# A change to a kernel

A Trainium2 kernel in Tile. Each change is traced through the code before it is run; then its result is given, and at the end why.

## The inputs

The reference program's inputs, by name, type and shape:

~~~text
x: float32 [4, 128, 64, 64]
L0_conv_pe: float32 [4096, 128]
L0_conv_norm_g: float32 [128]
L0_conv_norm_b: float32 [128]
L0_conv_conv1_w: float32 [128, 1, 3, 3]
L0_conv_conv1_b: float32 [128]
L0_conv_ca1_w: float32 [32, 128]
L0_conv_ca2_w: float32 [128, 32]
L0_conv_conv2_w: float32 [128, 1, 3, 3]
L0_conv_conv2_b: float32 [128]
L0_conv_head_w: float32 [1, 128]
L0_conv_head_b: float32 [1]
L0_conv_in_proj_w: float32 [512, 128]
L0_conv_conv1d_w: float32 [256, 4]
L0_conv_conv1d_b: float32 [256]
L0_conv_x_proj_w: float32 [40, 256]
L0_conv_dt_proj_w: float32 [256, 8]
L0_conv_dt_proj_b: float32 [256]
L0_conv_A_log: float32 [256, 16]
L0_conv_D: float32 [256]
L0_conv_out_proj_w: float32 [128, 256]
L1_attn_W_in: float32 [128, 512]
L1_attn_W_delta: float32 [256, 256]
L1_attn_W_B: float32 [256, 256]
L1_attn_W_C: float32 [256, 256]
L1_attn_W_out: float32 [256, 128]
L1_attn_A: float32 [256, 256]
L1_attn_D: float32 [256]
L1_ffn_sigma: float32 [16]
L1_ffn_phi: float32 [4096, 16]
L1_ffn_M_u: float32 [4, 3, 128, 128]
L1_ffn_M_phi_plus: float32 [4, 16, 128, 128]
L1_ffn_M_phi_minus: float32 [4, 16, 128, 128]
L1_ffn_log_weights: float32 [4]
L1_ffn_gumbel: float32 [4]
~~~

## The kernel

This version passes the check below. Parts that the changes do not touch are left out, as marked.

~~~python
from contextlib import ExitStack
import concourse.bass as bass
import concourse.tile as tile
from concourse import mybir
from concourse.masks import make_identity
from concourse._compat import with_exitstack
F32 = mybir.dt.float32
AF = mybir.ActivationFunctionType
ALU = mybir.AluOpType
PSUM = bass.MemoryType.PSUM
DRAM = bass.MemoryType.DRAM
AX = mybir.AxisListType.X
NB = 4
# ... lines 14 to 20 stand in the diff
    sm = ctx.enter_context(tc.tile_pool(name="a_sm", bufs=2))
    pm = ctx.enter_context(tc.tile_pool(name="a_pm", bufs=6, space=PSUM))
    ps1 = ctx.enter_context(tc.tile_pool(name="a_p1", bufs=2, space=PSUM))
    def load(name, shape, src):
        t = cp.tile(shape, F32, name=name)
        nc.sync.dma_start(t, src)
        return t
    def column(name, src):
        return load(name, [src.shape[0], 1], src.unsqueeze(1))
    w1 = load("w1", [128, 9], w["conv1_w"])
    w2 = load("w2", [128, 9], w["conv2_w"])
# ... lines 32 to 54 left out
    before = cp.tile([128, 2, 256], F32, name="before")
# ... lines 56 to 72 left out
        ps = pm.tile([128, 8, 64], F32, tag="mm", name="conv")
        sum_ = sm.tile([128, 8, 64], F32, tag="conv", name="sum", bufs=3)
# ... lines 75 to 103 left out
        gs = ps1.tile([128, 1], F32, tag="one", name="gs")
# ... lines 105 to 108 left out
        gs = ps1.tile([128, 1], F32, tag="one", name="gs")
# ... lines 110 to 119 left out
        for oy in range(4):
# ... lines 121 to 132 left out
                tp = pm.tile([128, 4, 128], F32, tag="mm", name="tp")
# ... lines 134 to 153 left out
    def ordered(b, xg, x1, mvx, r1, m1):
# ... lines 155 to 173 left out
        hid = ps1.tile([32, 1], F32, tag="one", name="hid")
# ... lines 175 to 177 left out
        cap = ps1.tile([128, 1], F32, tag="one", name="cap")
# ... lines 179 to 195 left out
        sc = ps1.tile([128, 2, 16], F32, tag="one", name="sc")
# ... lines 197 to 206 left out
        nc.scalar.activation(s1, sc, AF.Sigmoid, bias=head_b)
# ... lines 208 to 215 left out
        row = ps1.tile([128, 2, 128], F32, tag="one", name="row")
# ... lines 217 to 222 left out
        perm = sm.tile([128, 2, 256], F32, tag="perm", name="perm")
        for h in range(2):
            more = sm.tile([128, 1], F32, tag="more", name="more")
            same = sm.tile([128, 1], F32, tag="same", name="same")
# ... lines 227 to 233 left out
            nc.vector.tensor_tensor(more, more, same, ALU.add)
            nc.vector.tensor_scalar(perm[:, h, :], index, more, None, ALU.is_equal)
        yield
        for h in range(2):
            tp = ps1.tile([128, 2, 128], F32, tag="one", name="tp1")
            for k in range(2):
                nc.tensor.transpose(tp[:, k, :], perm[:, k, bass.ts(h, 128)], ident)
            pt = sm.tile([128, 256], F32, tag="pt", name="pt")
            nc.vector.tensor_copy(pt, tp.rearrange("p k j -> p (k j)"))
            nc.sync.dma_start(permd[:, b, h, :], pt)
        yield
        xn = xp.tile([128, 3 + L], F32, tag="xs", name="xn")
# ... lines 246 to 252 stand in the diff
                        ps[:, i, :], x1[:, h, o + i, :], perm[:, h, :], start=h == 0, stop=h == 1
# ... lines 254 to 260 stand in the diff
        def go(self, n=1000):
            for _ in range(n):
                try:
                    next(self.pieces)
# ... lines 265 to 270 stand in the diff
        rest = Pieces(ordered(b, *first.result))
        first = Pieces(tokens(b + 1)) if b + 1 < NB else Pieces(iter(()))
        first.go(1)
        for _ in range(4):
            rest.go(2)
            next(matrices, None)
        first.go(1)
        rest.go(2)
        first.go(1)
# ... lines 280 to 305 stand in the diff
        return t
# ... lines 307 to 329 stand in the diff
    states = pa.tile([128, 2, 2, SUB], F32, name="states")
    def middle():
# ... lines 332 to 385 stand in the diff
        ps = middle()
        for i in range(PJ // 128):
            for k in range(2):
                nc.tensor.matmul(
                    ps[:, bass.ts(i, 128)], yg[:, k, bass.ts(i, 128)], ow[:, k, :], start=k == 0, stop=k == 1
                )
        yield "post"
        ot = sm.tile([128, PJ // 128, 128], F32, tag="ot", name="ot", bufs=2)
        nc.scalar.copy(ot, ps.rearrange("p (i c) -> p i c", c=128))
        rows = omd[b].rearrange("h r o c -> (h r o) c")[bass.ts(unit, PJ)]
        nc.sync.dma_start(rows.rearrange("(i p) c -> p i c", p=128), ot)
    def put_back(b):
        def image(t, h, oy):
            return t[b].rearrange("c (y oy x) -> c y oy x", oy=4, x=64)[:, bass.ts(h, 8), oy, :]
        def load(i):
            h, oy = divmod(i, 4)
            xs = sm.tile([128, 8, 64], F32, tag="xs", name="xs", bufs=2)
            nc.sync.dma_start(xs, image(x, h, oy))
# ... lines 404 to 410 stand in the diff
        for i in range(8):
# ... lines 412 to 423 stand in the diff
            dst = xs.rearrange("c py (px ox) -> c py px ox", ox=4)
            nc.vector.tensor_tensor(
                dst, dst, ps.rearrange("c (ox py px) -> c py px ox", ox=4, px=16), ALU.add
            )
            nc.sync.dma_start(image(x2, h, oy), xs)
    units = [(b, unit) for b in range(NB) for unit in range(L // PJ)]
    pairs = NS // 2
    per = PJ // SUB * pairs
# ... lines 432 to 444 stand in the diff
        bc = wk.tile([128, 2, 2, SUB], F32, tag="bc", name="bcb", bufs=8)
        src = ready[n][4][:, 2 * g : 2 * g + 2, bass.ts(i, SUB)]
        for q in range(2):
            nc.sync.dma_start(bc[:, q], src[q].partition_broadcast(128))
        return bc
    def carry(j):
        n, i, g = place(j)
        if units[n][1] or i:
            cols = bass.ds(2 * g, NS // 2)
            af = ready[n][3]
            nc.gpsimd.tensor_tensor(af[:, i, cols, :], af[:, i, cols, :], last[:, cols, :], ALU.mult)
    def spread(j, bc):
# ... lines 457 to 467 left out
    def lift(j):
        n, i, g = place(j)
        for a in range(2):
            for k in range(2):
                nc.scalar.activation(
                    factors[j % 2][:, a, k, 1:], ready[n][1][:, k, SUB * i + 1 : SUB * i + SUB], AF.Exp,
                    scale=an[:, k, 2 * g + a : 2 * g + a + 1],
                )
    def shared(j):
        n, i, g = place(j)
        return g in ((1, 3, 5), (1, 4))[i]
    def scan(j, v):
        n, i, g = place(j)
        flat = "p n k t -> p (n k t)"
        h = v if shared(j) else states
        nc.vector.tensor_tensor_scan(
            h.rearrange(flat), factors[j % 2].rearrange(flat), v.rearrange(flat), 0.0, ALU.mult, ALU.add
        )
# ... lines 486 to 492 stand in the diff
        engine = nc.gpsimd if mine else nc.vector
        engine.tensor_tensor(p, h, bc[:, 1].unsqueeze(2).broadcast_to((128, 2, 2, SUB)), ALU.mult)
        return p
    y = {}
    def add_up(j, p):
        n, i, g = place(j)
        if g == 0:
            y[n, i] = ps_.tile([128, 2, SUB], F32, tag="y", name="y")
        t = y[n, i]
        for a in range(2):
            nc.tensor.matmul(
                t.rearrange("p k t -> p (k t)"), ident, p[:, a].rearrange("p k t -> p (k t)"),
                start=g == 0 and a == 0, stop=False, skip_group_check=True,
            )
        if g == pairs - 1:
            for k in range(2):
                nc.tensor.matmul(
                    t[:, k, :], diag[:, k, :], ready[n][0][:, k, bass.ts(i, SUB)], start=False, stop=True,
                    skip_group_check=True,
                )
    def gated(j):
        n, i, g = place(j)
        if i == 0:
            ygs[n] = big.tile([128, 2, PJ], F32, tag="yg", name="yg")
        cols = bass.ts(i, SUB)
        nc.vector.tensor_tensor(ygs[n][:, :, cols], y.pop((n, i)), ready[n][0][:, 2:4, cols], ALU.mult)
        if i == PJ // SUB - 1:
            b, unit = units[n]
            behind.append(output(b, unit, ygs.pop(n)))
            if unit == L // PJ - 1 and b < NB - 1:
                behind.append(put_back(b))
    class Work:
        def __init__(self, pieces):
            self.pieces = pieces
# ... lines 527 to 534 stand in the diff
    def beside(j):
        nonlocal rear, holder
        if holder:
# ... lines 538 to 545 stand in the diff
            extra.append(Work(following))
        while fronts and fronts[0].kind is None:
            fronts.pop(0)
        if (rear is None or rear.kind is None) and behind:
            rear = Work(behind.pop(0))
        for work in (*fronts, rear, *extra):
            if work and work.kind == "free":
                work.next()
        for work in (*fronts, rear, *extra):
            if work and work.kind == "mm" and holder is None:
# ... lines 556 to 562 stand in the diff
            if (j + 3) % (pairs // 2) == 0:
                carry(j + 3)
            vs[j + 3] = spread(j + 3, bcs[j + 3])
# ... lines 566 to 583 stand in the diff
            add_up(j - 1, prods.pop(j - 1))
        beside(j)
    add_up(steps - 1, prods.pop(steps - 1))
    gated(steps - 1)
    while holder or extra[0].kind or rear and rear.kind or behind:
        beside(steps)
TS = 512
NCH = L // TS
NT = TS // 128
GD = 8
VD = 4
NQ = 5
NK = 16
# ... lines 597 to 603 stand in the diff
    nc.sync.dma_start(gb, gumbel.partition_broadcast(128))
    sig = cp.tile([128, NK], F32, name="sig")
    nc.sync.dma_start(sig, sigma.partition_broadcast(128))
    nc.vector.tensor_tensor(lw, lw, gb, ALU.add)
    top = cp.tile([128, 1], F32, name="top")
    nc.vector.tensor_reduce(top, lw, AX, ALU.max)
    nc.vector.tensor_scalar(lw, lw, top, None, ALU.subtract)
    soft = cp.tile([128, 4], F32, name="soft")
    tot = cp.tile([128, 1], F32, name="tot")
    yield
    nc.scalar.activation(soft, lw, AF.Exp, accum_out=tot)
# ... lines 615 to 620 left out
    free = cp.tile([128, 1], F32, name="free")
# ... lines 622 to 628 left out
    nc.vector.tensor_tensor(wt, wt, soft, ALU.add)
    quarter = cp.tile([128, NK], F32, name="quarter")
    nc.vector.memset(quarter, 0.25)
    nc.gpsimd.tensor_tensor(sig, sig, quarter, ALU.pow)
    both = cp.tile([128, 4, NK], F32, name="both")
    for i in range(4):
        nc.vector.tensor_scalar(both[:, i, :], sig, wt[:, i : i + 1], None, ALU.mult)
    def branch_sums(dst, src, weight):
        for i in range(4):
            nc.scalar.activation(dst(3 - i), src(i), AF.Copy, scale=weight(i))
# ... lines 639 to 651 stand in the diff
    ahead = fetch(0)
    yield
    for k in range(NK):
        raw, ahead = ahead, fetch(k + 1) if k + 1 < NK else None
        sums = mp.tile([128, 2, 4, 128], F32, tag="sums", name="sums")
        branch_sums(lambda r: sums[:, :, r], lambda i: raw[:, :, i], lambda i: both[:, i, k : k + 1])
        pq = mp.tile([128, 2, 4, 128], F32, tag="pq", name="pq")
        nc.gpsimd.tensor_tensor(pq[:, 0], sums[:, 0], sums[:, 1], ALU.add)
        nc.gpsimd.tensor_tensor(pq[:, 1], sums[:, 0], sums[:, 1], ALU.subtract)
        for side in range(2):
            nc.sync.dma_start(pqd[k, side], pq[:, side])
# ... lines 663 to 677 stand in the diff
    sm = ctx.enter_context(tc.tile_pool(name="p_sm", bufs=2))
    dr = ctx.enter_context(tc.tile_pool(name="p_dr", bufs=2, space=DRAM))
    win, wbd, wc, wo, at = weights
    eps = first.tile([128, 1], F32, name="eps")
    nc.vector.memset(eps, 1e-5)
    def small():
        return sm.tile([128, 2 + TS], F32, tag="t2", name="t2", bufs=3)[:, 0:TS]
    def wide():
        return sm.tile([128, 2, TS], F32, tag="t4", name="t4", bufs=1)
    def middle():
        return psum[0]()
# ... lines 689 to 704 left out
        for _ in range(5):
# ... lines 706 to 714 left out
    af = first.tile([128, 2, 256], F32, name="af")
    sets = [set_of(first)]
    def tiles(n):
        if n and len(sets) < 2:
            sets.append(set_of(second[0]))
        u, c, vf = sets[n % 2]
        gate = dr.tile([128, 2, TS], F32, tag="gate", name="gate")
        delta = dr.tile([256, TS], F32, tag="delta", name="delta")
        return u, c, gate, delta, af, vf
    def project(b, ch, into):
        u, c, gate, delta, af, vf = into
# ... lines 726 to 738 left out
        ps = middle()
# ... lines 740 to 742 left out
        xn = small()
# ... lines 744 to 799 left out
def layer1(ctx: ExitStack, tc, ident, weights, work, psum, second, phi, pqd, mud, x, omd, permd, first, x2, x3, out):
# ... lines 801 to 803 left out
    big = ctx.enter_context(tc.tile_pool(name="s_big", bufs=1))
    wk = ctx.enter_context(tc.tile_pool(name="s_wk", bufs=2))
    sp = ctx.enter_context(tc.tile_pool(name="s_sp", bufs=3))
    dr = ctx.enter_context(tc.tile_pool(name="s_dr", bufs=2, space=DRAM))
    pa = ctx.enter_context(tc.tile_pool(name="s_pa", bufs=1, space=PSUM))
    pm = ctx.enter_context(tc.tile_pool(name="s_pm", bufs=1, space=PSUM))
    pc = ctx.enter_context(tc.tile_pool(name="s_pc", bufs=2, space=PSUM))
    pf = ctx.enter_context(tc.tile_pool(name="s_pf", bufs=1, space=PSUM))
    sm, small, wide, middle, normalise, tiles, project = work
    psum[0] = lambda: pm.tile([128, TS], F32, tag="mm", name="mm")
    second.append(big)
    wo, at = weights[3:]
# ... lines 816 to 826 left out
    def put_back():
        b = NB - 1
        image = lambda t, h, oy: t[b].rearrange("c (y oy x) -> c y oy x", oy=4, x=64)[:, bass.ts(h, 8), oy, :]
        for h in range(2):
            for oy in range(4):
                om = wide().rearrange("p r (i c) -> p r i c", i=4)
                for r in range(2):
                    nc.sync.dma_start(om[:, r], omd[b, r][:, bass.ts(oy, 4)])
                perm = small()[:, 0:256].rearrange("p (r j) -> p r j", r=2)
                nc.sync.dma_start(perm, permd[:, b, :, bass.ts(h, 128)])
                xs = small().rearrange("c (py x) -> c py x", x=64)
                nc.sync.dma_start(xs, image(x, h, oy))
                yield "mm"
                ps = middle()
                for ox in range(4):
                    for r in range(2):
                        nc.tensor.matmul(
                            ps[:, bass.ts(ox, 128)], om[:, r, ox, :], perm[:, r, :], start=r == 0, stop=r == 1
                        )
                yield "post"
                dst = xs.rearrange("c py (px ox) -> c py px ox", ox=4)
                nc.vector.tensor_tensor(
                    dst, dst, ps.rearrange("c (ox py px) -> c py px ox", ox=4, px=16), ALU.add
                )
                nc.sync.dma_start(image(x2, h, oy), xs)
    tokens = {}
    def output(b, ch, yt, gate):
        cols = bass.ts(ch, TS)
        xr = small()
# ... lines 856 to 866 left out
        ps = middle()
# ... lines 868 to 874 left out
        for r in range(2):
            for i in range(2):
                nc.tensor.transpose(tp[:, bass.ts(2 * r + i, 128)], pair[:, r, bass.ts(i, 128)], ident)
        yield "post"
        tk = small()
        nc.scalar.copy(tk, tp)
        yield "free"
        yield from normalise(tk.rearrange("p (i c) -> p i c", i=NT))
        yield "mm"
        if ch % 2 == 0:
            tokens[b, ch // 2] = sp.tile([128, 2, 4, 128], F32, tag="tok", name="tok", bufs=6)
        tok = tokens[b, ch // 2]
        ps = middle()
        nc.tensor.matmul(ps, flip, tk, start=True, stop=True)
        yield "post"
        nc.scalar.copy(tok[:, :, bass.ts(ch % 2, 2), :], ps.rearrange("p (r i c) -> p r i c", r=2, i=2))
        yield "mm"
        up = middle()
        for i in range(NT):
            nc.tensor.transpose(up[:, bass.ts(i, 128)], tk[:, bass.ts(i, 128)], ident)
        mu = small()[:, 0:384].rearrange("p (i c) -> p i c", i=3)
        nc.sync.dma_start(mu, mud[:, (0, 1, 2, 2, 3, 3, 3, 3)[ch]])
        yield "post"
        ut = sm.tile([128, 2 + TS], F32, tag="t2", name="ut", bufs=3)
        nc.scalar.copy(ut[:, 2:].rearrange("p (a q) -> p q a", q=2), up.rearrange("p (q a) -> p q a", q=2))
        if ch:
            nc.scalar.copy(ut[:, 0:2], halos[b % 2])
        else:
            nc.scalar.activation(ut[:, 0:2], ident[:, 0:2], AF.Copy, scale=0.0)
        nc.scalar.copy(halos[b % 2], ut[:, TS:])
        yield "mm"
        ps = middle()
        for i in range(3):
            nc.tensor.matmul(ps, mu[:, i, :], ut[:, bass.ds(2 - i, TS)], start=i == 0, stop=i == 2)
        yield "post"
        nc.vector.tensor_tensor(xr, xr, ps, ALU.add)
        nc.sync.dma_start(x3[b][:, cols], xr)
        if (b, ch) == (NB - 1, NCH - 2):
            add([(b, 3, [(3, range(2))], True, False)])
        elif (b, ch) == (NB - 1, NCH - 1):
            add([(b, 3, [(3, range(2, 4))], True, True)])
        elif ch % 2:
            block(b, ch // 2)
    later = []
    queue = []
    strips, mats = {}, {}
    row = 128 + L // 2
    now = [0]
    partial = dr.tile([2, 4, 2, 128, TS], F32, name="partial", bufs=1)
    def block(b, blk):
        if b < NB - 2:
            tasks = [(b, blk, range(blk + 1), False, True)]
# ... lines 927 to 933 left out
        add([(b, blk, [(src, range(4)) for src in srcs], *rest) for b, blk, srcs, *rest in tasks])
    def add(tasks):
        for task in tasks:
            queue.extend(
                (task, r, k, side, n)
                for r in range(2) for k in range(NK) for side in range(2) for n in range(len(task[2]))
            )
    def load(i):
        (b, blk, sources, _, _), r, k, side, which = queue[i]
        src = sources[which][0]
        if which == 0:
            segs = (0, 2) if blk == 0 else (min(blk + 1, 3), 1)
            pq = sp.tile([128, 2, 128], F32, tag="pq", name="pq", bufs=4)
            nc.sync.dma_start(pq[:, 0 : segs[1]], pqd[k, side][:, bass.ds(*segs)])
            mats[i] = pq
        lo = max(0, 512 * (blk - src) - 384)
        width = 896 if src < blk else 512
        strip = sp.tile([128, 896], F32, tag="strip", name="strip")
        start = (NK + k) * row + r if side else k * row + 1
        nc.sync.dma_start(strip[:, :width], bass.AP(phi.tensor, start + lo, [[1, 128], [1, width]]))
        strips[i] = strip, lo
    def products():
        issued = i = 0
        waiting = None
        fin = None
        xo = sofar = None
        def finish(item):
            nonlocal fin, xo, sofar
            (b, blk, sources, partly, full), r, k, side, pq, u = item
            first = 128 * sources[0][1][0] if sources[0][0] == blk else 0
# ... lines 964 to 972 left out
                fin = pf.tile([128, TS], F32, tag="fin", name="fin")
                if full and r == 0:
                    xo = sp.tile([128, 2 * TS], F32, tag="xo", name="xo", bufs=1)
# ... lines 976 to 982 left out
                sofar = sp.tile([128, TS], F32, tag="conved", name="sofar")
# ... lines 984 to 989 left out
                def add():
                    if full:
                        dst = o.rearrange("p (a q) -> p q a", q=2)[:, r, :]
                        nc.vector.tensor_tensor(dst, dst, f, ALU.add)
                        if r:
                            nc.sync.dma_start(out[b][:, bass.ts(blk, 2 * TS)], o)
                    else:
                        t = sp.tile([128, TS], F32, tag="conved", name="sum")
                        nc.scalar.copy(t, f)
                        nc.sync.dma_start(partial[b % 2, blk, r], t)
                later.append((now[0] + 3, "sum", add))
            return cost
        while True:
# ... lines 1003 to 1025 left out
                ps = pc.tile([128, TS], F32, tag="conv", name="conv")
# ... lines 1027 to 1038 left out
            if final:
                u = sp.tile([128, TS], F32, tag="conved", name="conved")
# ... lines 1041 to 1044 left out
                before, waiting = waiting, ((task, r, k, side, pq, u), now[0] + 1)
# ... lines 1046 to 1051 left out
        dl = wk.tile([128, VD, TS], F32, tag="dlb", name="dlb", bufs=3)
# ... lines 1053 to 1055 left out
        af, vf = ready[4:]
        last = lasts[b % 2]
# ... lines 1058 to 1077 left out
        first, second = (q % NQ, (q + 1) % NQ)
        ap = ring[:, first]
        steps = [list(x) for x in ap.ap]
# ... lines 1081 to 1093 left out
                yp[i // 2] = pm.tile([128, 2, GD, 32], F32, tag="mm", name="yp")
# ... lines 1095 to 1128 left out
    parts = [(b, ch) for b in range(NB - 2) for ch in range(NCH)]
    parts += [(b, ch) for ch in range(NCH) for b in (NB - 2, NB - 1)]
    ready = {0: first}
    dls = {}
    ring = wk.tile([128, NQ, VD, 2, TS], F32, name="ring", bufs=1)
    steps = 256 * len(parts)
    pieces = []
    side, kind = None, None
    spectral, credit = products(), 0
    def beside(n):
        if n:
            yield from output(*parts[n - 1], done.pop(n - 1), ready.pop(n - 1)[2])
        else:
            yield from put_back()
        if n + 1 < len(parts):
            ready[n + 1] = tiles(n + 1)
            yield from project(*parts[n + 1], ready[n + 1])
    done, takes = {}, []
    def fetch_y(n, d):
        for _ in range(2):
            if takes and takes[0][0] <= n - 1 or d >= 6 * GD and len(takes) > 1:
                m, take = takes.pop(0)
                if m not in done:
                    done[m] = big.tile([128, NT, 256], F32, tag="yt", name="yt", bufs=1)
                take(done[m])
    for k in range(-12, steps):
        now[0] = k
        j = k + 10
        if 0 <= j < steps and j % 128 == 0:
            carry(*parts[j // 256], j % 256, ready[j // 256])
        j = k + 6
        if 0 <= j < steps and j % VD == 0:
            spread(j // VD, j % 256, dls[j // VD], ready[j // 256])
        j = k + 1
        if 0 <= j < steps:
            lift(j % 256, factors[j % 2], dls[j // VD])
        j = k + 10
        if 0 <= j < steps and j % VD == 0:
            dls[j // VD] = fetch(j % 256, ready[j // 256])
        j = k + 2
        if 0 <= j < steps and j % VD == 0:
# ... lines 1170 to 1174 left out
        b, ch = parts[n]
# ... lines 1176 to 1182 left out
        if d == GD:
            side = beside(n)
            kind = next(side, None)
        at_step = d % GD
        if kind == "free" or (kind == "mm" and at_step == 6) or (kind == "post" and at_step == 7):
            kind = next(side, None)
        if at_step == GD - 1:
            fetch_y(n, d)
        pace = 1.4 if n < 2 * NCH else 1.7
        credit = min(credit + pace * TS, pace * TS)
        while credit > 0:
            cost = next(spectral)
            if cost == 0:
                break
            credit -= cost
    for piece in pieces:
        piece()
    while takes:
        fetch_y(len(parts), 0)
    idle = 0
    def go_on():
        nonlocal idle
        now[0] += 1
        due()
        idle = 0 if next(spectral) else idle + 1
    for _ in beside(len(parts)):
        go_on()
        go_on()
    idle = 0
    while idle < 16:
        go_on()
@with_exitstack
def conv_attn_hybrid(ctx: ExitStack, tc, w, out):
    nc = tc.nc
    const = ctx.enter_context(tc.tile_pool(name="const", bufs=1))
    dram = ctx.enter_context(tc.tile_pool(name="dram", bufs=1, space=DRAM))
    ident = const.tile([128, 128], F32, name="ident")
    make_identity(nc, ident)
    half = const.tile([128, 32], F32, name="half")
    nc.vector.memset(half, -0.5)
    x2 = dram.tile([NB, 128, L], F32, name="x2")
    x3 = dram.tile([NB, 128, L], F32, name="x3")
    x = w["x"]
    xnt = dram.tile([NB, 128, 3 + L], F32, name="xnt")
    pqd = dram.tile([NK, 2, 128, 4, 128], F32, name="pqd")
# ... lines 1228 to 1240 stand in the diff
    a = {k: np.asarray(v) for k, v in inputs.items()}
    l0 = {k[8:]: v for k, v in a.items() if k.startswith("L0_conv_")}
    w = {k: l0[k] for k in ("conv1_b", "conv2_b", "head_b", "norm_g", "norm_b", "conv1d_b", "dt_proj_b", "D", "A_log")}
    for k in ("ca1_w", "ca2_w", "head_w", "in_proj_w", "conv1d_w", "dt_proj_w", "out_proj_w"):
        w[k] = l0[k].T
    for k in ("conv1_w", "conv2_w"):
# ... lines 1247 to 1249 left out
    for to, of, n in ((0, 0, 8), (32, 8, NS), (64, 8 + NS, NS)):
        w["x_proj_w"][:, to : to + n] = l0["x_proj_w"][of : of + n].T
# ... lines 1252 to 1274 left out
~~~

## The check

Each version is built for the chip and then run in the instruction-level simulator with its race detector on. The run must end, and the outputs must be finite and agree with the reference within bounds. A version can fail by a data race, a semaphore race, a deadlock, NaN or inf, wrong values, a read of memory that it has not written, or a refusal by the build. The simulator fills memory that was never written with NaN and refuses most reads of bytes that still belong to an earlier tile. Tile gives a tile its slot at its first write; tiles of one tag take their slots in the order in which the code first writes them, while other ready work may be reordered; a deadlock over slots is found when the kernel is built.

## Change 1, to the kernel above

~~~diff
--- before.py
+++ after.py
@@ -14,7 +14,7 @@
 L = 4096
 PT = 4
 @with_exitstack
-def layer0_front(ctx: ExitStack, tc, ident, half, w, x, xnt, permd, pqd, mud):
+def layer0_front(ctx: ExitStack, tc, ident, half, w, x, xnt, permd, pqd, mud, consts, prepare, scan_first):
     nc = tc.nc
     cp = ctx.enter_context(tc.tile_pool(name="a_c", bufs=1))
     xp = ctx.enter_context(tc.tile_pool(name="a_x", bufs=1))
@@ -246,7 +246,8 @@
         nc.vector.memset(xn[:, 0:3], 0.0)
         ranked = xn[:, 3:].rearrange("c (r o) -> c o r", o=16)
         for o in range(0, 16, 2):
-            ps = pm.tile([128, 2, 256], F32, tag="mm", name="ranked")
+            final = b == NB - 1
+            ps = (ps1 if final else pm).tile([128, 2, 256], F32, tag="one" if final else "mm", name="ranked")
             for i in range(2):
                 for h in range(2):
                     nc.tensor.matmul(
@@ -254,7 +255,18 @@
                     )
             nc.scalar.activation(ranked[:, o : o + 2, :], ps, AF.Identity, bias=nb, scale=ng)
             yield
-        nc.sync.dma_start(xnt[b], xn)
+        (nc.scalar if final else nc.sync).dma_start(xnt[b], xn)
+    def start_of_scan():
+        prepare()
+        yield
+        xin = sm.tile([128, 3 + PJ], F32, tag="xin", name="xin", bufs=1)
+        bc = sm.tile([96, PJ], F32, tag="conv", name="bc", bufs=3)
+        into = (*scan_first[:2], None, None, scan_first[2])
+        middle = lambda: pm.tile([128, 512], F32, tag="mm", name="mm")
+        for kind in scan_project(nc, consts, xnt[0][:, 0 : 3 + PJ], into, xin, bc, middle):
+            if kind == "post":
+                continue
+            yield
     class Pieces:
         def __init__(self, pieces):
             self.pieces, self.result = pieces, None
@@ -265,6 +277,7 @@
                 except StopIteration as e:
                     self.result = self.result or e.value
                     return
+    opening = Pieces(start_of_scan())
     first = Pieces(tokens(0))
     first.go()
     for b in range(NB):
@@ -280,26 +293,20 @@
         rest.go(4)
         first.go(1)
         next(matrices, None)
+        if b == 2:
+            opening.go(2)
         rest.go(6)
         for n in (1, 1, 1, 1, 1, 1, 2, 2):
             first.go(1)
+            if b == 2:
+                opening.go(2)
             rest.go(n)
         first.go()
         rest.go()
 NS = 16
 SUB = 256
 PJ = 512
-@with_exitstack
-def layer0_scan(ctx: ExitStack, tc, ident, w, x, xnt, permd, x2, omd, psum, following):
-    nc = tc.nc
-    ctx.enter_context(tc.manual_schedule())
-    cp = ctx.enter_context(tc.tile_pool(name="b_c", bufs=1))
-    big = ctx.enter_context(tc.tile_pool(name="b_big", bufs=2))
-    sm = ctx.enter_context(tc.tile_pool(name="b_sm", bufs=1))
-    wk = ctx.enter_context(tc.tile_pool(name="b_wk", bufs=3))
-    dr = ctx.enter_context(tc.tile_pool(name="b_dr", bufs=2, space=DRAM))
-    pa = ctx.enter_context(tc.tile_pool(name="b_pa", bufs=1, space=PSUM))
-    ps_ = ctx.enter_context(tc.tile_pool(name="b_ps", bufs=1, space=PSUM))
+def scan_constants(nc, cp, w, ident):
     def load(name, shape, src):
         t = cp.tile(shape, F32, name=name)
         nc.sync.dma_start(t, src)
@@ -307,23 +314,76 @@
     def halves(name, src):
         return load(name, [128, 2], src.rearrange("(k p) -> p k", p=128))
     win = load("win", [128, 512], w["in_proj_w"])
-    perm_t = load("perm_t", [128, NB, 2, 256], permd)
     taps = load("taps", [128, 4, 256], w["conv1d_w"].partition_broadcast(128))
-    for i in range(4):
-        nc.vector.tensor_tensor(taps[:, i, :], taps[:, i, :], win[:, 0:256], ALU.mult)
     cb = halves("cb", w["conv1d_b"])
     xw = load("xw", [128, 2, 96], w["x_proj_w"].rearrange("(k p) m -> p k m", p=128))
     dw = load("dw", [8, 256], w["dt_proj_w"])
     db = halves("db", w["dt_proj_b"])
     dd = halves("dd", w["D"])
-    diag = cp.tile([128, 2, 128], F32, name="diag")
-    for k in range(2):
-        nc.vector.tensor_scalar(diag[:, k, :], ident, dd[:, k : k + 1], None, ALU.mult)
     an = load("an", [128, 2, NS], w["A_log"].rearrange("(k p) n -> p k n", p=128))
-    nc.scalar.activation(an, an, AF.Exp)
-    nc.vector.tensor_scalar(an, an, -1.0, None, ALU.mult)
     ow = load("ow", [128, 2, 128], w["out_proj_w"].rearrange("(k p) c -> p k c", p=128))
     last = cp.tile([128, NS, 2], F32, name="last")
+    diag = cp.tile([128, 2, 128], F32, name="diag")
+    consts = win, taps, cb, xw, dw, db, an, diag, ow, last
+    def prepare():
+        for i in range(4):
+            nc.vector.tensor_tensor(taps[:, i, :], taps[:, i, :], win[:, 0:256], ALU.mult)
+        for k in range(2):
+            nc.vector.tensor_scalar(diag[:, k, :], ident, dd[:, k : k + 1], None, ALU.mult)
+        nc.scalar.activation(an, an, AF.Exp)
+        nc.vector.tensor_scalar(an, an, -1.0, None, ALU.mult)
+    return consts, prepare
+def scan_project(nc, consts, xn, into, xin, bc, middle):
+    win, taps, cb, xw, dw, db = consts[:6]
+    xz, dt, _, _, bcd = into
+    nc.sync.dma_start(xin, xn)
+    yield "free"
+    yield "free"
+    for k in range(2):
+        yield "mm"
+        ps = middle()
+        for i in range(4):
+            nc.tensor.matmul(
+                ps, taps[:, i, bass.ts(k, 128)], xin[:, bass.ds(i, PJ)], start=i == 0, stop=i == 3
+            )
+        yield "hold"
+        yield "post"
+        nc.scalar.activation(xz[:, k, :], ps, AF.Identity, bias=cb[:, k : k + 1])
+    for k in range(2):
+        yield "mm"
+        ps = middle()
+        nc.tensor.matmul(ps, win[:, bass.ts(2 + k, 128)], xin[:, 3:], start=True, stop=True)
+        yield "post"
+        nc.scalar.copy(xz[:, 2 + k, :], ps)
+    yield "free"
+    nc.scalar.activation(xz, xz, AF.Silu)
+    yield "mm"
+    ps = middle()
+    for k in range(2):
+        nc.tensor.matmul(ps[:96], xw[:, k, :], xz[:, k, :], start=k == 0, stop=k == 1)
+    yield "post"
+    nc.scalar.copy(bc, ps[:96])
+    nc.sync.dma_start(bcd[0], bc[32 : 32 + NS, :])
+    nc.sync.dma_start(bcd[1], bc[64 : 64 + NS, :])
+    for k in range(2):
+        yield "mm"
+        ps = middle()
+        nc.tensor.matmul(ps, dw[:, bass.ts(k, 128)], bc[0:8, :], start=True, stop=True)
+        yield "post"
+        nc.scalar.activation(dt[:, k, :], ps, AF.Identity, bias=db[:, k : k + 1])
+    yield "free"
+    nc.scalar.activation(dt, dt, AF.Softplus)
+@with_exitstack
+def layer0_scan(ctx: ExitStack, tc, ident, w, x, xnt, permd, x2, omd, psum, following, consts, first, load_weights):
+    nc = tc.nc
+    ctx.enter_context(tc.manual_schedule())
+    big = ctx.enter_context(tc.tile_pool(name="b_big", bufs=2))
+    sm = ctx.enter_context(tc.tile_pool(name="b_sm", bufs=1))
+    wk = ctx.enter_context(tc.tile_pool(name="b_wk", bufs=3))
+    dr = ctx.enter_context(tc.tile_pool(name="b_dr", bufs=2, space=DRAM))
+    pa = ctx.enter_context(tc.tile_pool(name="b_pa", bufs=1, space=PSUM))
+    ps_ = ctx.enter_context(tc.tile_pool(name="b_ps", bufs=1, space=PSUM))
+    win, taps, cb, xw, dw, db, an, diag, ow, last = consts
     factors = [pa.tile([128, 2, 2, SUB], F32, name=f"f{i}") for i in range(2)]
     for da in factors:
         nc.vector.memset(da[:, :, :, 0:1], 0.0)
@@ -332,54 +392,19 @@
         return ps_.tile([128, 512], F32, tag="mm", name="mm")
     psum.append(middle)
     def project(b, unit, into):
-        xz, dt, dx, af, bcd = into
         xin = big.tile([128, 3 + PJ], F32, tag="xin", name="xin")
-        nc.sync.dma_start(xin, xnt[b][:, bass.ds(PJ * unit, 3 + PJ)])
+        bc = big.tile([96, PJ], F32, tag="bc", name="bc")
+        yield from scan_project(nc, consts, xnt[b][:, bass.ds(PJ * unit, 3 + PJ)], into, xin, bc, middle)
         yield "free"
-        yield "free"
-        for k in range(2):
-            yield "mm"
-            ps = middle()
-            for i in range(4):
-                nc.tensor.matmul(
-                    ps, taps[:, i, bass.ts(k, 128)], xin[:, bass.ds(i, PJ)], start=i == 0, stop=i == 3
-                )
-            yield "hold"
-            yield "post"
-            nc.scalar.activation(xz[:, k, :], ps, AF.Identity, bias=cb[:, k : k + 1])
-        for k in range(2):
-            yield "mm"
-            ps = middle()
-            nc.tensor.matmul(ps, win[:, bass.ts(2 + k, 128)], xin[:, 3:], start=True, stop=True)
-            yield "post"
-            nc.scalar.copy(xz[:, 2 + k, :], ps)
-        yield "free"
-        nc.scalar.activation(xz, xz, AF.Silu)
-        yield "mm"
-        ps = middle()
-        for k in range(2):
-            nc.tensor.matmul(ps[:96], xw[:, k, :], xz[:, k, :], start=k == 0, stop=k == 1)
-        yield "post"
-        bc = big.tile([96, PJ], F32, tag="bc", name="bc")
-        nc.scalar.copy(bc, ps[:96])
-        nc.sync.dma_start(bcd[0], bc[32 : 32 + NS, :])
-        nc.sync.dma_start(bcd[1], bc[64 : 64 + NS, :])
-        for k in range(2):
-            yield "mm"
-            ps = middle()
-            nc.tensor.matmul(ps, dw[:, bass.ts(k, 128)], bc[0:8, :], start=True, stop=True)
-            yield "post"
-            nc.scalar.activation(dt[:, k, :], ps, AF.Identity, bias=db[:, k : k + 1])
-        yield "free"
-        nc.scalar.activation(dt, dt, AF.Softplus)
-        yield "free"
-        nc.gpsimd.tensor_tensor(dx, dt, xz[:, 0:2, :], ALU.mult)
+        yield from factors_of_carry(into)
+    def factors_of_carry(into):
+        nc.gpsimd.tensor_tensor(into[2], into[1], into[0][:, 0:2, :], ALU.mult)
         yield "free"
         yield "free"
         for i in range(PJ // SUB):
             for k in range(2):
                 nc.scalar.activation(
-                    af[:, i, :, k], an[:, k, :], AF.Exp, scale=dt[:, k, SUB * i : SUB * i + 1]
+                    into[3][:, i, :, k], an[:, k, :], AF.Exp, scale=into[1][:, k, SUB * i : SUB * i + 1]
                 )
     def output(b, unit, yg):
         yield "mm"
@@ -404,7 +429,11 @@
             om = sm.tile([128, 2, 4, 128], F32, tag="om", name="om", bufs=2)
             for r in range(2):
                 nc.sync.dma_start(om[:, r], omd[b, r][:, bass.ts(oy, 4)])
+            if oy == 0:
+                perms[h] = sm.tile([128, 2, 128], F32, tag="perm", name="perm", bufs=2)
+                nc.sync.dma_start(perms[h], permd[:, b, :, bass.ts(h, 128)])
             return xs, om
+        perms = {}
         for _ in range(3):
             yield "free"
         ahead = load(0)
@@ -412,12 +441,13 @@
             h, oy = divmod(i, 4)
             (xs, om), ahead = ahead, load(i + 1) if i < 7 else None
             yield "free"
+            yield "free"
             yield "mm"
             ps = middle()
             for ox in range(4):
                 for r in range(2):
                     nc.tensor.matmul(
-                        ps[:, bass.ts(ox, 128)], om[:, r, ox, :], perm_t[:, b, r, bass.ts(h, 128)],
+                        ps[:, bass.ts(ox, 128)], om[:, r, ox, :], perms[h][:, r, :],
                         start=r == 0, stop=r == 1,
                     )
             yield "post"
@@ -432,13 +462,16 @@
     steps = per * len(units)
     def place(j):
         return j // per, j % per // pairs, j % pairs
-    def tiles():
+    sets = [first[:2]] + [
+        (big.tile([128, 4, PJ], F32, name=f"xz{i}", bufs=1), big.tile([128, 2, PJ], F32, name=f"dt{i}", bufs=1))
+        for i in (1, 2)
+    ]
+    def tiles(n):
         return (
-            big.tile([128, 4, PJ], F32, tag="xz", name="xz", bufs=3),
-            big.tile([128, 2, PJ], F32, tag="dt", name="dt", bufs=3),
+            *sets[n % 3],
             big.tile([128, 2, PJ], F32, tag="dx", name="dx", bufs=3),
             big.tile([128, PJ // SUB, NS, 2], F32, tag="af", name="af"),
-            dr.tile([2, NS, PJ], F32, tag="bcd", name="bcd"),
+            dr.tile([2, NS, PJ], F32, tag="bcd", name="bcd") if n else first[2],
         )
     def fetch(j):
         n, i, g = place(j)
@@ -486,7 +519,8 @@
         return h
     def keep(j, h):
         n, i, g = place(j)
-        nc.vector.tensor_copy(last[:, 2 * g : 2 * g + 2, :], h[:, :, :, SUB - 1])
+        engine = nc.gpsimd if shared(j) else nc.vector
+        engine.tensor_copy(last[:, 2 * g : 2 * g + 2, :], h[:, :, :, SUB - 1])
     def product(j, h, bc):
         mine = shared(j)
         p = wk.tile([128, 2, 2, SUB], F32, tag="pp" if mine else "p", name="p", bufs=2 if mine else 3)
@@ -527,8 +561,8 @@
             self.next()
         def next(self):
             self.kind = next(self.pieces, None)
-    ready, ygs, behind = {0: tiles()}, {}, []
-    for _ in project(*units[0], ready[0]):
+    ready, ygs, behind = {0: tiles(0)}, {}, []
+    for _ in factors_of_carry(ready[0]):
         pass
     fronts, extra, rear, holder = [], [], None, None
     ahead = [1]
@@ -538,8 +572,8 @@
             keep = holder.kind == "hold"
             holder.next()
             holder = holder if keep else None
-        if ahead[0] < len(units) and j >= per * (ahead[0] - 1) - 9:
-            ready[ahead[0]] = tiles()
+        if ahead[0] < len(units) and j >= per * (ahead[0] - 1) - 13:
+            ready[ahead[0]] = tiles(ahead[0])
             fronts.append(Work(project(*units[ahead[0]], ready[ahead[0]])))
             ahead[0] += 1
         if j == steps - 64:
@@ -556,7 +590,9 @@
                 work.next()
                 holder = work
     bcs, vs, prods, states_of = {}, {}, {}, {}
-    for j in range(-9, steps):
+    for j in range(-5, steps):
+        if j == 10:
+            load_weights()
         if 0 <= j + 5 < steps:
             bcs[j + 5] = fetch(j + 5)
         if 0 <= j + 3 < steps:
@@ -566,18 +602,22 @@
         if 0 <= j + 1 < steps:
             lift(j + 1)
         if j < 0:
-            beside(j)
+            if j == -1:
+                for _ in range(5):
+                    beside(j)
             continue
         if j and shared(j - 1):
-            prods[j - 1] = product(j - 1, states_of.pop(j - 1), bcs.pop(j - 1))
+            h = states_of.pop(j - 1)
+            keep(j - 1, h)
+            prods[j - 1] = product(j - 1, h, bcs.pop(j - 1))
         h = scan(j, vs.pop(j))
-        if j >= 2 and (j - 2) % pairs == pairs - 1:
-            gated(j - 2)
         if shared(j):
             states_of[j] = h
         else:
             prods[j] = product(j, h, bcs.pop(j))
-        keep(j, h)
+            keep(j, h)
+        if j >= 2 and (j - 2) % pairs == pairs - 1:
+            gated(j - 2)
         if j >= 3 and shared(j - 3):
             add_up(j - 3, prods.pop(j - 3))
         if j and not shared(j - 1):
@@ -597,7 +637,7 @@
 def spectral_weights(ctx, tc, sigma, m_u, m_plus, m_minus, log_w, gumbel, pqd, mud):
     nc = tc.nc
     cp = ctx.enter_context(tc.tile_pool(name="w_c", bufs=1))
-    mp = ctx.enter_context(tc.tile_pool(name="w_m", bufs=2))
+    mp = ctx.enter_context(tc.tile_pool(name="w_m", bufs=1))
     lw = cp.tile([128, 4], F32, name="lw")
     gb = cp.tile([128, 4], F32, name="gb")
     nc.sync.dma_start(lw, log_w.partition_broadcast(128))
@@ -639,13 +679,13 @@
         for i in range(1, 4):
             nc.gpsimd.tensor_tensor(dst(3 - i), dst(3 - i), dst(4 - i), ALU.add)
     for k in range(3):
-        raw = mp.tile([128, 2, 4, 128], F32, tag="raw", name="mu")[:, 0]
+        raw = mp.tile([128, 2, 4, 128], F32, tag="raw", bufs=2, name="mu")[:, 0]
         nc.sync.dma_start(raw, m_u[:, k].rearrange("i d e -> d i e"))
         sums = mp.tile([128, 2, 4, 128], F32, tag="sums", name="mue")[:, 0]
         branch_sums(lambda r: sums[:, r], lambda i: raw[:, i], lambda i: wt[:, i : i + 1])
         nc.sync.dma_start(mud[:, :, k], sums)
     def fetch(k):
-        raw = mp.tile([128, 2, 4, 128], F32, tag="raw", name="raw")
+        raw = mp.tile([128, 2, 4, 128], F32, tag="raw", bufs=2, name="raw")
         nc.sync.dma_start(raw[:, 0], m_plus[:, k].rearrange("i d e -> d i e"))
         nc.sync.dma_start(raw[:, 1], m_minus[:, k].rearrange("i d e -> d i e"))
         return raw
@@ -663,15 +703,16 @@
         yield
 def layer1_weights(nc, pool, w_in, w_delta, w_b, w_c, w_out, a_t):
     win = pool.tile([128, 512], F32, name="win")
-    nc.sync.dma_start(win, w_in)
     wbd = pool.tile([128, 2, 512], F32, name="wbd")
-    for t, s in ((wbd[:, :, 0:256], w_b), (wbd[:, :, 256:512], w_delta)):
-        nc.sync.dma_start(t, s.rearrange("(k p) n -> p k n", p=128))
     wo = pool.tile([128, 2, 128], F32, name="wo")
-    nc.sync.dma_start(wo, w_out.rearrange("(k p) n -> p k n", p=128))
     at = pool.tile([128, 2, 256], F32, name="at")
-    nc.sync.dma_start(at, a_t.rearrange("(k p) d -> p k d", p=128))
-    return win, wbd, w_c.rearrange("(k p) n -> p k n", p=128), wo, at
+    def load():
+        nc.sync.dma_start(win, w_in)
+        for t, s in ((wbd[:, :, 0:256], w_b), (wbd[:, :, 256:512], w_delta)):
+            nc.sync.dma_start(t, s.rearrange("(k p) n -> p k n", p=128))
+        nc.sync.dma_start(wo, w_out.rearrange("(k p) n -> p k n", p=128))
+        nc.sync.dma_start(at, a_t.rearrange("(k p) d -> p k d", p=128))
+    return (win, wbd, w_c.rearrange("(k p) n -> p k n", p=128), wo, at), load
 def projection(ctx, tc, ident, half, weights, x2, psum, second):
     nc = tc.nc
     first = ctx.enter_context(tc.tile_pool(name="p_1", bufs=1))
@@ -1228,13 +1269,21 @@
     mud = dram.tile([128, 4, 3, 128], F32, name="mud")
     permd = dram.tile([128, NB, 2, 256], F32, name="permd")
     omd = dram.tile([NB, 2, 128, 16, 128], F32, name="omd")
-    layer0_front(tc, ident, half, w, x, xnt, permd, pqd, mud)
+    early = ExitStack()
+    start = early.enter_context(tc.tile_pool(name="start", bufs=1, side="right"))
+    consts, prepare = scan_constants(nc, start, w, ident)
+    scan_first = (
+        start.tile([128, 4, PJ], F32, name="xz0"), start.tile([128, 2, PJ], F32, name="dt0"),
+        dram.tile([2, NS, PJ], F32, name="bcd0"),
+    )
+    layer0_front(tc, ident, half, w, x, xnt, permd, pqd, mud, consts, prepare, scan_first)
     pool = ctx.enter_context(tc.tile_pool(name="weights", bufs=1))
-    weights = layer1_weights(nc, pool, *(w[k] for k in ("W_in", "W_delta", "W_B", "W_C", "W_out", "A")))
+    weights, load_weights = layer1_weights(nc, pool, *(w[k] for k in ("W_in", "W_delta", "W_B", "W_C", "W_out", "A")))
     psum, second = [], []
     work = projection(ctx, tc, ident, half, weights, x2, psum, second)
     first = work[-2](0)
-    layer0_scan(tc, ident, w, x, xnt, permd, x2, omd, psum, work[-1](0, 0, first))
+    layer0_scan(tc, ident, w, x, xnt, permd, x2, omd, psum, work[-1](0, 0, first), consts, scan_first, load_weights)
+    early.close()
     layer1(tc, ident, weights, work, psum, second, w["phi"], pqd, mud, x, omd, permd, first, x2, x3, out)
 def laid_out(inputs):
     import numpy as np
~~~

### Trace

1. The diff in order.
   - `layer0_front` takes `consts, prepare, scan_first`.
   - For `b == 3`, `ranked` moves from `pm` tag "mm" to `ps1` tag "one", and the `xnt` store moves to `nc.scalar`.
   - `start_of_scan` projects unit 0 inside the front, using `xin`, `bc` (tag "conv"), `xz0`, `dt0` and `bcd0`. It is driven by `opening.go(2)` at `b == 2`.
   - `scan_constants` and `scan_project` are split out, and `perm_t` goes.
   - `put_back` loads `perms[h]` (tag "perm", bufs 2) and gains a second `yield "free"` per image.
   - `xz`/`dt` become three fixed sets, indexed `n % 3`.
   - `keep` for shared steps goes to gpsimd, one step later. `gated` moves behind `product`.
   - The front lead goes from 9 to 13. The loop starts at -5 with five `beside` calls at j = -1. `load_weights` runs at j = 10.
   - `w_m` gets bufs 1, with "raw" at 2.
   - The layer 1 weight loads are deferred, and pool `start` sits on the right side until `early.close()`.

2. Does `opening` finish? `start_of_scan` yields once after `prepare`. The non-"post" yields of `scan_project` are 2 free, 4 mm/hold, 2 mm, 1 free, 1 mm, 2 mm and 1 free, which is 13. That is 14 yields, so 15 `next` calls. `opening.go(2)` runs 1 + 8 times at b = 2, giving 18. It finishes, and Softplus on `dt0` is issued. `xnt[0]` was stored while b = 0 was handled. `into` has five entries, matching `xz, dt, _, _, bcd = into`. Closed.

3. `prepare` scales `taps`, `diag` and `an` in the first `opening` call, before the first matmul that reads `taps`. `load_weights` fills `win`, `wbd`, `wo` and `at` at j = 10. The `following` generator is first advanced at `if j == steps - 64`, with steps = 16 * 32 = 512, so at 448. Closed.

4. Is `keep` still ahead of `carry`? `carry(j+3)` for g = 0 runs at j ≡ 5 mod 8 and reads g = 0..3 of `last`. The latest shared one there is g = 3, kept at step 4. For g = 4 it runs at j ≡ 1 and reads g = 4..7. Steps 6 and 7 are unshared, and step 5 (or 4) is kept by step 6. For a shared step, `h` is `v`, in SBUF, so gpsimd may read it. The unshared `states` in PSUM stay on vector. The Trainium skill's PSUM page bars GpSimd from PSUM, and this code respects that. Closed.

5. Is unit 1 ready? One project under `beside`, counted from its creation B1:
   - B1 ends at the second free. B2 passes to mm and issues matmuls, ending in hold. B3 reaches post.
   - B4 does the second k's matmuls, ending in hold. B5 reaches post.
   - B6 and B7 issue the two z matmuls. B8 copies, runs Silu, and issues the xw matmul.
   - B9 stores `bcd` and issues dt matmul 0. B10 issues dt matmul 1. B11 releases the holder and runs Softplus. B12 writes `dx`. B14 writes `af`.

   For unit 1, B1..B5 fall at j = -1, B9 at j = 3 and B14 at j = 8. `fetch(16)` is at j = 11 and `carry(16)` at j = 13. Closed.

6. Slots in steady state, with unit n created at j = 16(n-1) - 13 ≡ 3 mod 16. `bcd` of n is written at 16n - 21. `xz` of n is written from 16n - 26, after the last `gated` of n-3 at 16n - 31. `af` of n is written at 16n - 16, and the last spread of n-2 is at 16n - 20. All in order.

7. Does the rear work keep up? The front comes first in `for work in (*fronts, rear, *extra)`, so it holds `holder` from B2 to B10, that is j ≡ 4..12. It releases at ≡ 13. The rear can take `holder` only at j ≡ 13, 14, 15, 0, 1, 2, 3.
   After a post, `holder.next()` brings `put_back` to its first free, and the free loop brings it to the second free. The mm loop finds "free", so one `beside` is lost. Each image therefore takes two calls, and four images fit per 16 steps (≡ 13, 15, 1, 3).

8. Run of the first `put_back`:
   - Step 129: `gated(127)` appends `output(0,7)` and `put_back(0)`. The output issues its matmuls at 129.
   - Step 130: the output ends and `put_back` starts, reaching free 2. Step 131: free 3. Step 132: loads, first free. Step 133: second free. Step 134: mm, with the front holding.
   - Images 0..3 take `holder` at 141, 143, 145 and 147.
   - Step 148 (≡ 4): the front takes it. Images 4..7 go at 157, 159, 161 and 163.
   - Step 164: `put_back` ends and `rear = Work(behind.pop(0))` becomes the output of unit 8, queued since 145. Its kind is "mm", but 164 ≡ 4 and the front takes `holder` first. Its matmuls on `yg` are issued only at 173.

9. What does the late output hold? `ygs[n] = big.tile([128, 2, PJ], F32, tag="yg", name="yg")` has no `bufs`, so the pool's 2 apply. `yg` of unit n is first written at `gated(16n + 7)`, at step 16n + 9: unit 8 at 137, unit 9 at 153, unit 10 at 169. Unit 10 needs unit 8's slot, whose last readers, the matmuls in `output`, come at step 173, four steps after the write.

10. Can those matmuls go ahead anyway? The scan runs under `tc.manual_schedule()`, so the written order is taken as the order on each engine. The vector write at 169 waits for unit 8's matmuls on TensorE. Before those stand `add_up` matmuls such as `add_up(170)`, issued at step 171. Its product follows `gated(167)` on vector, through `scan(170)` into `states`. Vector waits for TensorE and TensorE for vector, a cycle. The PSUM page states that matmuls start and complete in program order, so the hardware does not lift them forward.

11. Test of the same count on the passing version. The lead was 9, so the front held ≡ 8..0 and the rear had ≡ 1..7. With a single free, an image took one `beside`. Images 0..2 went at 133, 134 and 135, and 3..7 at 145..149. The output of unit 8 issued at 150, well ahead of 169. The model agrees with the passing code, and the added yield plus the shifted window use up the margin.

12. Remaining places. `perms` has two slots: image 4 loads the second, and the next batch reuses them after the earlier readers. `gated(j-2)` still precedes `add_up(j-1)`, which takes the single "y" tile at g = 0. Total SBUF growth with pool `start` cannot be formed from the printed lines.

13. Weighing. Steps 2 to 6 close. Steps 8 to 10 give a slot cycle on tag "yg" at step 169 that follows from printed lines, provided the manual schedule keeps code order. Space refusal stays possible but unsupported. The forecast is that the build finds a deadlock over the `yg` slots while the first `put_back` delays the output of unit 8.

Verdict before the run: it deadlocks (chance of passing: 10 in 100).

### Result

The version deadlocked.

~~~text
DeadlockException: Deadlock detected!
Tile yg_6586 (needed by I-6587, InstTensorTensor from kernel.py::552) is waiting for a slot of tag 'yg' (without tag= or offset=, a tile's tag is its name) of pool 'b_big' (bufs=2); all of that tag's slots are held by yg_5842, yg_6220.
Tile y_6588 (needed by I-6589, InstMatmult from kernel.py::537) is waiting for a slot of tag 'y' (without tag= or offset=, a tile's tag is its name) of pool 'b_ps' (bufs=1); all of that tag's slots are held by y_6411.
If the tiles on a line above must be live at the same time, raise bufs= for their tag or give some of them another tag.
  line 1320, in kernel: with tile.TileContext(nc) as tc:
~~~

## Trying a fix

Steps 8 to 10 found this fault: yg_6586, wanted by I-6587, is unit 10's tile, while yg_5842 and yg_6220 are those of units 8 and 9 in bufs=2. Tile y_6588 waits behind it for y_6411. A third slot keeps both the added yield and the longer lead.

~~~diff
--- before.py
+++ after.py
@@ -548,5 +548,5 @@
         n, i, g = place(j)
         if i == 0:
-            ygs[n] = big.tile([128, 2, PJ], F32, tag="yg", name="yg")
+            ygs[n] = big.tile([128, 2, PJ], F32, tag="yg", name="yg", bufs=3)
         cols = bass.ts(i, SUB)
         nc.vector.tensor_tensor(ygs[n][:, :, cols], y.pop((n, i)), ready[n][0][:, 2:4, cols], ALU.mult)
~~~

Unit 8's output issues its matmuls at 173, units 9 and 10 follow at 174 and 175, and unit 11 first writes at 185, so three slots suffice; later batches repeat this. The slot costs 4 KiB per partition, against 8 KiB freed by perm_t and 2 KiB taken by perms, so the scan stays below its passing total. A race or another deadlock that this one hid, in the front or in layer 1, remains possible. Chance of passing: 77 in 100.

The patched version passed the check.

The run confirms that a third "yg" slot clears both waits and fits in memory; it shows neither the step numbers nor the space totals, and the patched version was not run on a chip. One number given before the run is wrong: unit 10's output is queued only by `gated(175)` at step 177, so its matmuls issue at 177, not at 175. The count of slots stands, since unit 11's write at 185 needs only the slot of unit 8, whose matmuls issue at 173. The patch cures the fault and keeps the whole change, giving up 4 KiB per partition. The output of unit 8 still comes late, since `behind` puts it after `put_back`; a separate list for that work is another place to mend.

## Why change 1 failed

The rule that decides the case is the page's on slots: tiles of one tag share their `bufs`, here the pool's 2 for "yg", and a slot is free only after its tile's last access, here the read by matmuls queued in `behind`. Before the change the lead of 9 and the single free issued unit 8's matmuls at 150, ahead of the write at 169.

The nearer link than step 10's is in step 169 itself: `add_up(168)` has g = 0 and needs the one "y" tile, which `gated(167)` has still to read, and unit 8's matmuls stand behind it on TensorE.

On a chip. The build stops while the instructions are being ordered, so no program exists and nothing reaches a chip.

The trace in hindsight. Steps 7 to 10 decided it: the `holder` window, the image steps 141 to 163, the output at 173 and the `yg` write at 169 all recount. Step 10 closes the cycle through `add_up(170)` and `states`. That dependence exists, but the message names a nearer one, the single "y" slot. Step 12 touched that tile and did not link it. Step 10 assumed that `tc.manual_schedule()` keeps code order; the reported pair agrees with this. Step 12 left the SBUF total open; the patched version builds even with one more `yg` slot.

To carry over. When a change adds yields to a background generator or shifts the window of a higher-priority one that shares its engine turn, recount when each queued consumer frees its rotating tile, against the step that writes the tile `bufs` places later.
